# Gated-scan attention and Hadamard feed-forward layer with seven-product block multiplies

A Trainium2 kernel in Tile, and a series of changes to it. Each change is traced through the code, then its result is given.

For each of four batches the kernel normalizes `x`, forms gates and a scan in `attn_unit`, projects through `wo` in `attn_out`, and runs a gated feed-forward in `ffn_unit` and `ffn_out`. Every large product is done by `seven`, which issues the seven block products of `ORDER` on the TensorEngine and copies or adds their PSUM banks into SBUF tiles. `run` steps through a unit's products k = 0 to 6 and, after the steps that its tables name, traces deferred work: entries of `acts`, callbacks in `beside[k]`, and in `slot()` one entry of `fill`, while `scaled` is served at P2, P7 and P3, and `sums` there at the rate in `pace`. The rows of `w2` are Hadamard-transformed piece by piece through `w2_p` and stored to the scratch tensor `w2_h`; normalized rows go through the scratch `xnd` and are read back by `load_fold`. Data dependencies follow the order in which instructions are traced, and the TensorEngine and SP queues keep program order.

## The inputs

The reference program's inputs, by name, type and shape:

~~~text
L0_attn_hidden_states: float32 [4, 512, 512]
L0_attn_Wi: float32 [512, 512]
L0_attn_Wf: float32 [512, 512]
L0_attn_Wg: float32 [512, 512]
L0_attn_Wo: float32 [512, 512]
L0_attn_gnorm_w: float32 [512]
L0_ffn_W1: float32 [2048, 512]
L0_ffn_W2: float32 [512, 2048]
L0_ffn_W3: float32 [2048, 512]
~~~

## The kernel

This version passes the check below.

~~~python
from collections import deque
from contextlib import ExitStack
from functools import partial
import concourse.bass as bass
import concourse.tile as tile
from concourse import mybir
from concourse.bass import ts
from concourse.masks import make_identity
from concourse._compat import with_exitstack
F32 = mybir.dt.float32
AF = mybir.ActivationFunctionType
ALU = mybir.AluOpType
P = 128
EPS = 1e-5
A11, A12, A21, A22, S1, S2, S4 = range(7)
S3 = A21
B11, B21, B22, B12, T1, T2, T4 = range(7)
T3 = B12
W2 = 0, 4, 5, 3, 6, 2, 1
ORDER = (
    ("P1", A11, B11, "X", True),
    ("P2", A12, B21, "Y", True),
    ("P6", S2, T2, "X", False),
    ("P5", S1, T1, "Z", True),
    ("P7", S3, T3, "X", False),
    ("P3", S4, B22, "Z", False),
    ("P4", A22, T4, "X", False),
)
@with_exitstack
def kernel_body(
    ctx: ExitStack,
    tc: tile.TileContext,
    x: bass.AP,
    wi: bass.AP,
    wf: bass.AP,
    wg: bass.AP,
    wo: bass.AP,
    gnorm: bass.AP,
    w1: bass.AP,
    w2: bass.AP,
    w3: bass.AP,
    had: bass.AP,
    out: bass.AP,
):
    nc = tc.nc
    B, T, D = x.shape
    FF = w1.shape[1]
    NT = T // P
    ND = D // P
    NF = FF // P
    NJ = NF // 2
    NU = NF // 2
    NS = 2
    H = T // 2
    URGENT, SOON = 400, 200
    assert B == 4 and T == 512 and D == 512
    const = ctx.enter_context(tc.tile_pool(name="const", bufs=1))
    xpool = ctx.enter_context(tc.tile_pool(name="x", bufs=3))
    stream = ctx.enter_context(tc.tile_pool(name="stream", bufs=5))
    stream2 = ctx.enter_context(tc.tile_pool(name="stream2", bufs=4))
    work = ctx.enter_context(tc.tile_pool(name="work", bufs=1))
    small = ctx.enter_context(tc.tile_pool(name="small", bufs=2))
    psum = ctx.enter_context(tc.tile_pool(name="psum", bufs=8, space=bass.MemoryType.PSUM))
    scratch = ctx.enter_context(
        tc.tile_pool(name="scratch", bufs=1, space=bass.MemoryType.DRAM)
    )
    ctx.enter_context(
        tc.manual_schedule(engines={mybir.EngineType.PE, mybir.EngineType.SP})
    )
    def bank(name):
        return psum.tile([P, 2, H], F32, tag="ps", name=name)
    fill = deque()
    def slot():
        if fill:
            make = fill.popleft()
            if make is not None:
                make()
    beside = {}
    acts = deque()
    scaled = deque()
    sums = deque()
    pace = {}
    FULL, SLOW, NONE = (
        {"P2": a, "P7": b, "P3": c}
        for a, b, c in ((1, 1, 3), (0, 1, 1), (0, 0, 0))
    )
    pace.update(FULL)
    def run(products, dense):
        pieces = {0: 1, 2: 1, 3: 1, 5: 1, 6: 1} if dense else {0: 1, 3: 2}
        for k, make in enumerate(products):
            make()
            for _ in range(min(pieces.get(k, 0), len(acts))):
                with behind("copy"):
                    acts.popleft()()
            for other in beside.pop(k, ()):
                other()
            if dense or k in (1, 3, 5, 6):
                slot()
    def flush():
        while fill:
            slot()
    xs = {}
    def load_x(b):
        xs[b] = xpool.tile([P, NT, D], F32, tag="x", name=f"x_{b}")
        for i in range(NT):
            eng = nc.scalar if b == 0 else nc.sync
            last = eng.dma_start(out=xs[b][:, i, :], in_=x[b, ts(i, P), :])
        return last
    saved = {}
    def combine_left(t, eng, steps=(0, 1)):
        if 0 in steps:
            eng.tensor_add(t[:, S1], t[:, A21], t[:, A22])
            eng.tensor_sub(t[:, S2], t[:, S1], t[:, A11])
        if 1 not in steps:
            return
        eng.tensor_sub(t[:, S3], t[:, A11], t[:, A21])
        return eng.tensor_sub(t[:, S4], t[:, A12], t[:, S2])
    def combine_right(t, eng):
        eng.tensor_sub(t[:, T1], t[:, B12], t[:, B11])
        read["T2"] = eng.tensor_sub(t[:, T2], t[:, B22], t[:, T1])
        eng.tensor_sub(t[:, T3], t[:, B22], t[:, B12])
        eng.tensor_sub(t[:, T4], t[:, B21], t[:, T2])
    def kept(key, t):
        name = "_".join(map(str, key))
        saved[key] = scratch.tile([P, 7, H], F32, tag=name, name=f"s_{name}")
        nc.gpsimd.dma_start(out=saved[key], in_=t)
    def stream_tile(key, b, pool=stream):
        return pool.tile([P, 7, H], F32, tag="w", name="_".join(map(str, (*key, b))))
    def again(key, b, pool=stream):
        t = stream_tile(key, b, pool)
        nc.sync.dma_start(out=t, in_=saved[key])
        return t
    def weight(src, name, m, b):
        key = name, m
        if key in saved:
            return again(key, b).rearrange("p s (c f) -> p s c f", c=2)
        t = stream_tile(key, b)
        half = src.shape[1] // 2
        for h in range(2):
            cols = slice(h * half + m * P, h * half + (m + 1) * P)
            nc.sync.dma_start(
                out=t[:, 2 * h : 2 * h + 2].rearrange("p k (c f) -> p (k c) f", c=2),
                in_=src[:, cols].rearrange("(p c) f -> p c f", p=P),
            )
        uncombined.append((key, t))
        return t.rearrange("p s (c f) -> p s c f", c=2)
    uncombined = []
    def combine_weights(n=None, steps=(0, 1)):
        for _ in range(len(uncombined) if n is None else n):
            key, t = uncombined.pop(0)
            read["combined"] = combine_left(t, nc.vector, steps)
            if 1 in steps:
                kept(key, t)
            else:
                uncombined.append((key, t))
    attn_w, ffn_w = {}, {}
    def load_attn_w(b, u):
        if u < 2:
            attn_w[b, u] = weight(wi, "wi", u, b), weight(wf, "wf", u, b)
        else:
            attn_w[b, u] = weight(wg, "wg", 0, b), weight(wg, "wg", 1, b)
    def load_ffn_w(b, m):
        ffn_w[b, m] = weight(w1, "w1", m, b), weight(w3, "w3", m, b)
    h_sb = const.tile([P, P], F32, tag="had", name="had")
    nc.sync.dma_start(out=h_sb, in_=had)
    gn_sb = const.tile([P, ND], F32, tag="gn", name="gn")
    def load_constants():
        nc.gpsimd.dma_start(out=gn_sb, in_=gnorm.rearrange("(c p) -> p c", p=P))
    ident = const.tile([P, P], F32, tag="ident", name="ident")
    make_identity(nc, ident)
    half_t = const.tile([P, 1], F32, tag="half", name="half")
    nc.vector.memset(half_t, 0.5)
    unused_t = const.tile([P, 1], F32, tag="unused", name="unused")
    power_t = const.tile([P, NT], F32, tag="power", name="power")
    nc.vector.memset(power_t, -0.5)
    ones_t = const.tile([P, 1], F32, tag="ones", name="ones")
    nc.vector.memset(ones_t, 1.0)
    read = {}
    def behind(what):
        return tc.issue_after(read[what].ins)
    def inverse_root(mv, eps, name):
        n = mv.shape[1]
        r = small.tile([P, n], F32, tag="rs", name=f"rs_{name}", bufs=8)
        if isinstance(eps, float):
            read["rs"] = nc.vector.tensor_scalar(r, mv[:, :, 1], eps, None, ALU.add)
        else:
            nc.vector.tensor_add(r, mv[:, :, 1], eps)
        read["power"] = nc.gpsimd.tensor_tensor(r, r, power_t[:, 0:n], ALU.pow)
        return r
    xns, xnd = {}, {}
    ON_TENSOR = ("a", 0), ("a", 1)
    def normalize_tiles(b, name, i0, n, later=False):
        if (name, b) not in xns:
            xns[name, b] = work.tile(
                [P, NT, D], F32, tag="wide", name=f"xn_{name}_{b}", bufs=3
            )
        t = xns[name, b]
        st = small.tile([P, n, 6], F32, tag=f"st{n}", name=f"st_{name}_{b}_{i0}")
        mv = small.tile([P, n, 2], F32, tag=f"mv{n}", name=f"mv_{name}_{b}_{i0}")
        for k in range(n):
            nc.vector.bn_stats(st[:, k, :], xs[b][:, i0 + k, :])
            nc.vector.bn_aggr(mv[:, k, :], st[:, k, :])
        r = inverse_root(mv, EPS, f"{name}_{b}_{i0}")
        nb = small.tile([P, n], F32, tag="nb", name=f"nb_{name}_{b}_{i0}", bufs=8)
        def bias():
            read["nb"] = nc.vector.scalar_tensor_tensor(
                nb, mv[:, :, 0], -1.0, r, ALU.mult, ALU.mult
            )
        if later != "bias":
            bias()
        def apply(tiles=range(n)):
            if later == "bias":
                bias()
            for k in tiles:
                x_t, to = xs[b][:, i0 + k, :], t[:, i0 + k, :]
                if (name, b) not in ON_TENSOR:
                    x_t = x_t.rearrange("p (i a c) -> p i c a", c=ND, a=32)
                    to = to.rearrange("p (i c a) -> p i c a", c=ND, a=32)
                read["xn"] = nc.scalar.activation(
                    to, x_t, AF.Identity, bias=nb[:, k : k + 1], scale=r[:, k : k + 1]
                )
            if (name, b) not in ON_TENSOR:
                if (name, b) not in xnd:
                    xnd[name, b] = scratch.tile(
                        [NT, P, D], F32, tag=f"xn_{name}_{b}", name=f"xnd_{name}_{b}"
                    )
                if tiles[-1] == n - 1:
                    nc.gpsimd.dma_start(
                        out=xnd[name, b][i0 : i0 + n].rearrange("t p d -> p t d"),
                        in_=t[:, i0 : i0 + n, :],
                    )
        if later:
            return apply
        apply()
    def normalize_first():
        for i in range(NT):
            with ExitStack() as order:
                if i:
                    order.enter_context(behind("rs" if i == 1 else "nb"))
                apply = normalize_tiles(0, "a", i, 1, "bias")
                if i == NT - 1:
                    return apply
                apply()
            read["xn", i] = read["xn"]
    class OutputNorm:
        def __init__(self, b, y, eps, name):
            self.b, self.y, self.eps, self.name = b, y, eps, name
            self.st = small.tile([P, NT, 2, 6], F32, tag="sto", name=f"st_{name}_{b}")
            self.mv = small.tile([P, NT, 2], F32, tag="mvo", name=f"mv_{name}_{b}")
        def quarter(self, i, j, tiles=(0, 1)):
            for t in tiles:
                nc.vector.bn_stats(
                    self.st[:, 2 * i + t, j, :], self.y[:, i, t, ts(j, H)]
                )
        def half(self, i, then, at_once=False):
            b, mv = self.b, self.mv[:, 2 * i : 2 * i + 2]
            eps = self.eps if isinstance(self.eps, float) else self.eps[b][:, 2 * i : 2 * i + 2]
            name = f"{self.name}_{b}_{i}"
            with tc.high_priority(offset=SOON * i):
                for t in range(2):
                    nc.vector.bn_aggr(mv[:, t, :], self.st[:, 2 * i + t])
                r = inverse_root(mv, eps, name)
                nm = small.tile([P, 2], F32, tag="nb", name=f"nm_{name}", bufs=8)
                self.last = nc.vector.tensor_scalar(nm, mv[:, :, 0], -1.0, None, ALU.mult)
            def residual(t):
                x_t = xs[b][:, 2 * i + t, :]
                nc.vector.scalar_tensor_tensor(
                    x_t, self.y[:, i, t, :], r[:, t : t + 1], x_t, ALU.mult, ALU.add
                )
            def piece(t):
                y_t = self.y[:, i, t, :]
                nc.scalar.activation(y_t, y_t, AF.Identity, bias=nm[:, t : t + 1])
                if at_once and t == 0:
                    return
                for k in range(2) if at_once else (t,):
                    then(partial(residual, k), k)
            for t in range(2):
                if at_once:
                    with tc.high_priority(offset=SOON * i):
                        piece(t)
                else:
                    acts.append(partial(piece, t))
    xts = {}
    def transposes(b, name):
        xn = xns.pop((name, b))
        xt = work.tile([P, 7, 2, H], F32, tag="xt", name=f"xt_{name}_{b}", bufs=2)
        xts[name, b] = xt
        pt = []
        def make(h):
            if h == 0:
                pt.extend(bank(f"pt_{name}_{b}_{c}") for c in range(ND))
            for i in range(2 * h, 2 * h + 2):
                for c in range(ND):
                    nc.tensor.transpose(pt[c][:, h, ts(i % 2, P)], xn[:, i, c::ND], ident)
            with tc.high_priority(offset=URGENT):
                for c in range(ND):
                    to = xt[:, (B11, B12)[h] if c < 2 else (B21, B22)[h], c % 2, :]
                    if c % 2 and (h == 0 or (name, b) == ("a", 0)):
                        read["first"] = nc.scalar.copy(to, pt[c][:, h, :])
                    else:
                        read["xt"] = nc.vector.tensor_copy(to, pt[c][:, h, :])
                if h:
                    combine_right(xt, nc.vector)
        return [partial(make, h) for h in range(2)]
    folds = {}
    def load_fold(b, name, tag="wide"):
        G = T // 64
        if tag == "ht":
            t = [
                work.tile([P, G, P], F32, tag=tag, name=f"fold_{name}_{b}_{h}", bufs=4)
                for h in range(2)
            ]
        else:
            both = work.tile([P, 2, G, P], F32, tag=tag, name=f"fold_{name}_{b}", bufs=3)
            t = [both[:, h] for h in range(2)]
        folds[name, b] = t
        rows = xnd[name, b].rearrange("t p d -> (t p) d")
        for h in range(2):
            for i in range(4):
                nc.sync.dma_start(
                    out=t[h][ts(i, 32)],
                    in_=rows[ts(h, H), ts(i, P)].rearrange("(g q) k -> q g k", q=32),
                )
    def transpose_fold(b, name):
        fold = folds.pop((name, b))
        xt = work.tile([P, 7, 2, H], F32, tag="xt", name=f"xt_{name}_{b}", bufs=2)
        xts[name, b] = xt
        def make(h):
            if h == 2:
                combine_right(xt, nc.vector)
                return
            for c in range(ND):
                to = xt[:, (B11, B12)[h] if c < 2 else (B21, B22)[h], c % 2]
                nc.vector.transpose(
                    to.rearrange("p (g q) -> p g q", q=32), fold[h][:, :, ts(c, 32)]
                )
        return [partial(make, h) for h in range(3)]
    def seven(name, multiply, quarter, done=None, add=False, by_tile=False):
        ps = {}
        def make(what, a, bb, which, first):
            if first:
                ps[which] = bank(f"{which}_{name}")
            multiply(ps[which], a, bb, first)
            split = by_tile and what == "P4"
            q = {"P1": (0, 0), "P5": (1, 1), "P6": (0, 1), "P2": (0, 0), "P7": (1, 1),
                 "P3": (0, 1), "P4": (1, 0)}[what]
            to = quarter(*q)
            with tc.high_priority(offset=URGENT):
                if split:
                    for t in range(2):
                        nc.vector.tensor_add(to[:, t], ps[which][:, t], to[:, t])
                        done(*q, t)
                elif what in ("P2", "P7", "P3") or add:
                    read[what] = nc.vector.tensor_add(to, ps[which], to)
                else:
                    read["copy"] = nc.scalar.copy(to, ps[which])
            if what in ("P2", "P7", "P3", "P4") and done is not None and not split:
                done(*q)
            if what in ("P2", "P7", "P3") and not by_tile:
                while scaled and scaled[0][0] == 0:
                    acts.append(scaled.popleft()[1])
                for entry in scaled:
                    entry[0] -= 1
                for _ in range(min(pace[what], len(sums))):
                    with tc.issue_after(read[what].ins):
                        sums.popleft()()
        return [partial(make, *step) for step in ORDER]
    def project(ws, xt, name, after, dense=False):
        d = work.tile([P, 2, 2, T], F32, tag="d", name=f"d_{name}", bufs=2)
        def multiply(ps, a, bb, first):
            for n, w in enumerate(ws):
                for c in range(2):
                    nc.tensor.matmul(
                        ps[:, n, :], w[:, a, c, :], xt[:, bb, c, :],
                        start=first and n == 0 and c == 0, stop=c == 1,
                        skip_group_check=True,
                    )
        def done(i, j):
            if (i, j) == (1, 0):
                after(d)
        run(seven(name, multiply, lambda i, j: d[:, :, i, ts(j, H)], done), dense)
    def into_left(t, a, b2, c=None):
        to = t[:, 0:4] if c is None else t[:, 0:4, c]
        nc.vector.tensor_mul(
            to.rearrange("p (t k) f -> p k t f", t=2),
            a.rearrange("p k (t f) -> p k t f", t=2),
            b2.rearrange("p k (t f) -> p k t f", t=2),
        )
    os_, ogs, ves = {}, {}, {}
    def attn_unit(b, u, dense=False):
        def gates(d):
            v, gate = d[:, 0], d[:, 1]
            nc.scalar.activation(gate, gate, AF.Tanh, scale=0.5)
            nc.scalar.activation(v, v, AF.Silu)
            nc.vector.scalar_tensor_tensor(v, gate, 1.0, v, ALU.subtract, ALU.mult)
            nc.scalar.activation(gate, gate, AF.Identity, bias=half_t, scale=0.5)
            if u == 0:
                os_[b] = work.tile([P, 2, 2, T], F32, tag="o", name=f"o_{b}")
            def scan(h):
                nc.vector.tensor_tensor_scan(
                    os_[b][:, u, h, :], gate[:, h, :], v[:, h, :], 0.0, ALU.mult, ALU.add
                )
            def second():
                with behind("P7"), tc.high_priority(offset=URGENT):
                    scan(1)
            scan(0)
            beside.setdefault(4, []).append(second)
        def output_gate(d):
            o = os_[b]
            og = work.tile([P, 7, 2, H], F32, tag="og", name=f"og_{b}")
            for m in range(2):
                nc.scalar.activation(d[:, m], d[:, m], AF.Silu)
                with tc.high_priority(offset=SOON if b == 1 else 0):
                    into_left(og, o[:, m], d[:, m], m)
            with tc.high_priority(offset=SOON if b == 1 else 0):
                combine_left(og, nc.vector)
            ogs[b] = og
            def square(m):
                nc.scalar.activation(o[:, m], o[:, m], AF.Square)
                if m:
                    nc.vector.tensor_add(o[:, 0], o[:, 0], o[:, 1])
                    nc.vector.tensor_add(o[:, 0, 0], o[:, 0, 0], o[:, 0, 1])
            acts.insert(1, partial(square, 1))
            acts.appendleft(partial(square, 0))
        project(
            attn_w.pop((b, u)), xts["a", b], f"a_{b}_{u}", gates if u < 2 else output_gate,
            dense,
        )
    def squares(b):
        o = os_.pop(b)
        ss = psum.tile([P, NT], F32, tag="ps", name=f"ss_{b}")
        for i in range(NT):
            nc.tensor.matmul(
                ss[:, i : i + 1], o[:, 0, 0, ts(i, P)], ones_t, start=True, stop=True
            )
        ves[b] = small.tile([P, NT], F32, tag="ve", name=f"ve_{b}")
        nc.vector.tensor_scalar(ves[b], ss, EPS / D, 4 * EPS * EPS, ALU.mult, ALU.add)
    wo_t = {}
    def attn_out(b):
        y = {}
        w = wo_t[0] if b < 3 else [again(("wo", c), b, stream2) for c in range(2)]
        def multiply(ps, a, bb, first):
            og = ogs[b]
            if not y:
                y[0] = work.tile([P, 2, 2, D], F32, tag="wide", name=f"y_{b}", bufs=3)
            for t in range(2):
                for c in range(2):
                    nc.tensor.matmul(
                        ps[:, t, :], og[:, a, c, ts(t, P)], w[c][:, bb, :],
                        start=first and t == 0 and c == 0, stop=c == 1,
                        skip_group_check=True,
                    )
        def done(i, j):
            with tc.high_priority(offset=SOON):
                if (i, j) == (0, 0):
                    y[1] = OutputNorm(b, y[0], ves, "y")
                sums.append(partial(y[1].quarter, i, j))
                def norm(residual, t):
                    sums.append(residual)
                    if t == 0:
                        return
                    def scales():
                        apply = normalize_tiles(b, "f", 2 * i, 2, True)
                        scaled.extend([1, partial(apply, range(t, t + 1))] for t in range(2))
                    sums.append(scales)
                if j == 1 - i:
                    sums.append(partial(y[1].half, i, norm))
        steps = seven(f"y_{b}", multiply, lambda i, j: y[0][:, i, :, ts(j, H)], done)
        return steps[:4] + [partial(squares, b)] + steps[4:]
    hts, outs = {}, {}
    def ffn_unit(b, m, dense=False):
        def hidden(d):
            nc.scalar.activation(d[:, 0], d[:, 0], AF.Silu)
            ht = work.tile([P, 7, H], F32, tag="ht", name=f"ht_{b}_{m}", bufs=4)
            into_left(ht, d[:, 0], d[:, 1])
            combine_left(ht, nc.vector)
            hts[b, m] = ht
        project(ffn_w.pop((b, m)), xts["f", b], f"f_{b}_{m}", hidden, dense)
    down_w = {}
    def load_down_w(b, part):
        for m in range(part * NS, (part + 1) * NS):
            down_w[b, m] = again(("w2", m), b, stream2)
    def ffn_out(b, part):
        ms = range(part * NS, (part + 1) * NS)
        w = {m: down_w.pop((b, m)) for m in ms}
        def multiply(ps, a, bb, first):
            if b not in outs:
                outs[b] = work.tile([P, 2, 2, D], F32, tag="wide", name=f"f_{b}", bufs=3)
            for t in range(2):
                for m in ms:
                    nc.tensor.matmul(
                        ps[:, t, :], hts[b, m][:, a, ts(t, P)], w[m][:, W2[bb], :],
                        start=first and t == 0 and m == ms[0], stop=m == ms[-1],
                        skip_group_check=True,
                    )
        norm = {}
        end = b == B - 1 and ms[-1] == NU - 1
        held = []
        def done(i, j, tile=None):
            if not norm:
                norm[0] = OutputNorm(b, outs[b], EPS, "f")
            def store(residual, t):
                if not end:
                    sums.append(residual)
                    if t:
                        sums.append(partial(stores, range(2 * i, 2 * i + 2)))
                    return
                held.append(residual)
                if len(held) == NT:
                    with tc.issue_after(norm[0].last.ins):
                        for make in held:
                            make()
                    stores(range(NT))
            def stores(tiles):
                for t in tiles:
                    if b < B - 1:
                        eng = nc.gpsimd
                    else:
                        eng = nc.scalar if t == NT - 2 else nc.sync
                    eng.dma_start(out=out[b, ts(t, P), :], in_=xs[b][:, t, :])
            if not end:
                sums.append(partial(norm[0].quarter, i, j))
                if j == 1 - i:
                    sums.append(partial(norm[0].half, i, store))
                return
            with tc.high_priority(offset=SOON * i):
                norm[0].quarter(i, j, (0, 1) if tile is None else (tile,))
            if j == 1 - i and tile != 0:
                norm[0].half(i, store, True)
        return seven(
            f"po_{b}_{part}", multiply, lambda i, j: outs[b][:, i, :, ts(j, H)],
            done if ms[-1] == NU - 1 else None, add=part > 0, by_tile=end,
        )
    def load_wo():
        w = [stream_tile(("wo", c), 0, stream2) for c in range(2)]
        for c in range(2):
            for k, blocks in enumerate(((B11, B12), (B21, B22))):
                row = (2 * k + c) * P
                nc.sync.dma_start(
                    out=w[c][:, blocks[0] : blocks[1] + 1 : blocks[1] - blocks[0]],
                    in_=wo[row : row + P].rearrange("p (n f) -> p n f", n=2),
                )
        return w
    def scale_wo(w, c):
        for k, blocks in enumerate(((B11, B12), (B21, B22))):
            t = w[c][:, blocks[0] : blocks[1] + 1 : blocks[1] - blocks[0]]
            g = gn_sb[:, 2 * k + c : 2 * k + c + 1]
            nc.scalar.activation(t, t, AF.Identity, scale=g)
    def combine_wo(w):
        for c in range(2):
            combine_right(w[c], nc.vector)
            kept(("wo", c), w[c])
    w2_h = scratch.tile([P, NF, D], F32, tag="w2h", name="w2_h")
    w2_rows = w2.rearrange("(r p) f -> p r f", p=P)
    w2_quarters = w2.rearrange("(r u l) f -> l r u f", u=2, l=P // 2)
    HALVES = 4
    w2_p = []
    def chunks(j):
        r = NU * (j // 4) + j // 2 % 2 + 4 * (j % 2)
        return slice(r, r + 3, 2)
    def load_w2(pieces):
        for j in pieces:
            if j in (4, 5):
                t = stream2.tile([P, 3, D], F32, tag="w", name=f"w2p_{j}")
            else:
                t = work.tile([P, 3, D], F32, tag="ht", name=f"w2p_{j}", bufs=4)
            if j >= HALVES:
                for b, r in enumerate((chunks(j).start, chunks(j).start + 2)):
                    nc.sync.dma_start(
                        out=t[ts(b, P // 2), 0:2, :], in_=w2_quarters[:, r, :, :]
                    )
            else:
                rows = w2_rows[:, chunks(j), :]
                for k in ((0, 1), (1, 2)) if j == 0 else ((0, 2),):
                    nc.sync.dma_start(
                        out=t[:, k[0] : k[1], :], in_=rows[:, k[0] : k[1], :]
                    )
            w2_p.append(t)
    def transform_high(j, k):
        p = psum.tile([P, D], F32, tag="ps", name=f"h_{j}_{k}")
        t = w2_p[j]
        nc.tensor.matmul(p, h_sb, t[:, k, :], start=True, stop=True)
        nc.scalar.mul(t[:, k, :], p, 1.0 / FF**0.5)
    def butterfly_u(j):
        t = w2_p[j]
        nc.vector.tensor_add(t[:, 2], t[:, 0], t[:, 1])
        nc.vector.tensor_sub(t[:, 0], t[:, 0], t[:, 1])
    def transform_quarters(j):
        ps = [psum.tile([P, D], F32, tag="ps", name=f"h_{j}_{b}") for b in range(2)]
        t, Q = w2_p[j], P // 2
        for b, u in ((0, 0), (1, 1), (0, 1), (1, 0)):
            nc.tensor.matmul(
                ps[b][ts(u, Q)], h_sb[ts(b, Q), 0:Q], t[ts(b, Q), 0 if u else 2, :],
                start=True, stop=True,
            )
        for b in range(2):
            nc.scalar.mul(t[:, b, :], ps[b], 1.0 / FF**0.5)
    def butterfly_a(g):
        x, y = w2_p[2 * g], w2_p[2 * g + 1]
        nc.vector.tensor_add(x[:, 2], x[:, 0], y[:, 0])
        nc.vector.tensor_sub(y[:, 0], x[:, 0], y[:, 0])
        nc.vector.tensor_add(x[:, 0], x[:, 1], y[:, 1])
        nc.vector.tensor_sub(y[:, 1], x[:, 1], y[:, 1])
    def butterfly_b(g):
        x, y = w2_p[2 * g], w2_p[2 * g + 1]
        nc.vector.tensor_add(x[:, 1], x[:, 2], x[:, 0])
        nc.vector.tensor_sub(x[:, 2], x[:, 2], x[:, 0])
        nc.vector.tensor_sub(y[:, 2], y[:, 0], y[:, 1])
        nc.vector.tensor_add(y[:, 1], y[:, 0], y[:, 1])
        for k, t in enumerate((x, y)):
            nc.gpsimd.dma_start(out=w2_h[:, chunks(2 * g + k), :], in_=t[:, 1:3])
    low_w = {}
    def load_low(p):
        ms = range(p * NS, (p + 1) * NS)
        if p == 1:
            pair = work.tile([P, NS, 7, H], F32, tag="og", name="w2_23")
            tiles = [pair[:, k] for k in range(NS)]
        else:
            tiles = [stream_tile(("w2", m), 0, stream2) for m in ms]
        for n, k in ((1, 4), (0, 0)):
            for m, t in zip(ms, tiles):
                nc.sync.dma_start(
                    out=t[:, k : k + 2].rearrange("p k f -> p (k f)"),
                    in_=w2_h[:, n * NU + m, :],
                )
        for m, t in zip(ms, tiles):
            down_w[0, m] = low_w[m] = t
    def low_pair(p):
        x, y = (low_w[m] for m in range(p * NS, (p + 1) * NS))
        for k, to in ((4, 2), (0, 4)):
            nc.vector.tensor_add(x[:, to : to + 2], x[:, k : k + 2], y[:, k : k + 2])
            nc.vector.tensor_sub(y[:, to : to + 2], x[:, k : k + 2], y[:, k : k + 2])
    def low_tile(m):
        t = low_w[m]
        nc.vector.tensor_add(t[:, W2[B11]], t[:, 4], t[:, 2])
        nc.vector.tensor_sub(t[:, 4:6], t[:, 4:6], t[:, 2:4])
        nc.vector.scalar_tensor_tensor(
            t[:, W2[T2]], t[:, 3], -2.0, t[:, W2[B11]], ALU.mult, ALU.add
        )
        nc.scalar.mul(t[:, W2[T3]], t[:, 3], -2.0)
        nc.vector.tensor_sub(t[:, W2[T4]], t[:, W2[B21]], t[:, W2[T2]])
        nc.vector.tensor_sub(t[:, W2[T1]], t[:, W2[B22]], t[:, W2[T2]])
        kept(("w2", m), t)
    def low_step(k, what, make, at):
        def step():
            with behind(what):
                make(at)
        beside.setdefault(k, []).append(step)
    def warm_up():
        p = psum.tile([P, P], F32, tag="ps", name="warm")
        for _ in range(12):
            nc.tensor.matmul(p, ident, ident, start=True, stop=True)
    def high(j0, j1):
        return [partial(transform_high, j, k) for j in range(j0, j1) for k in range(2)]
    quarters = [partial(transform_quarters, j) for j in range(HALVES, NJ)]
    load_w2(range(0, 1))
    with tc.issue_after(load_x(0).ins):
        nc.scalar.activation(unused_t, half_t, AF.Silu)
    load_w2(range(1, 2))
    load_attn_w(0, 0)
    load_w2(range(2, 4))
    load_attn_w(0, 1)
    load_x(1)
    load_attn_w(0, 2)
    wo_t[0] = load_wo()
    warm_up()
    with tc.high_priority():
        last_tile = normalize_first()
    first, second = transposes(0, "a")
    with behind(("xn", 1)):
        for make in high(0, 1):
            make()
    with behind(("xn", 2)):
        first()
    with tc.high_priority(), behind("first"), behind("xt"):
        last_tile()
    with behind("xn"):
        for make in high(1, 2):
            make()
    later = uncombined[2:]
    del uncombined[2:]
    with behind("xt"):
        combine_weights(2, (0,))
    with behind("power"):
        load_constants()
    def second_half():
        second()
        with behind("T2"):
            combine_weights(2, (1,))
        uncombined.extend(later)
    fill.extend([second_half] + high(2, HALVES) + [None] * 2)
    attn_unit(0, 0, True)
    with behind("P2"):
        combine_weights(2)
        nc.vector.tensor_scalar(gn_sb, gn_sb, -1.0, None, ALU.mult)
        butterfly_a(0)
        butterfly_b(0)
    attn_unit(0, 1)
    with behind("P3"):
        with tc.high_priority(offset=URGENT):
            combine_weights(2)
        with tc.high_priority(offset=SOON):
            apply = [normalize_tiles(1, "a", i, 2, True) for i in (0, 2)]
    load_attn_w(1, 0)
    load_w2(range(HALVES, NJ))
    def behind_copy(*makes):
        with behind("copy"):
            for make in makes:
                make()
    fill.extend(
        [None, partial(behind_copy, *apply)] + transposes(1, "a")
    )
    for k, c in ((0, 0), (2, 1)):
        beside.setdefault(k, []).append(
            partial(behind_copy, partial(scale_wo, wo_t[0], c))
        )
    attn_unit(0, 2)
    load_attn_w(1, 1)
    load_x(2)
    def beside_copies(b, places):
        with behind("P7"):
            late = [normalize_tiles(b, "a", i, 2, True) for i in (0, 2)]
        for t, place in enumerate(places):
            yield place, partial(behind_copy, partial(late[t // 2], range(t % 2, t % 2 + 1)))
    def transpose_beside(b, name, places=((1, "P2"), (4, "P7"), (6, "P3"))):
        def step(make, what):
            with behind(what), tc.high_priority(offset=SOON):
                make()
        for make, (k, what) in zip(transpose_fold(b, name), places):
            beside.setdefault(k, []).append(partial(step, make, what))
    fill.extend([None] * 3 + attn_out(0) + quarters[-4:])
    for k, what, make, at in (
        (1, "P2", combine_wo, wo_t[0]),
        (4, "P7", butterfly_a, 1), (5, "P3", butterfly_b, 1),
        (6, "P3", butterfly_u, 4), (6, "P3", butterfly_u, 5),
    ):
        low_step(k, what, make, at)
    attn_unit(1, 0, True)
    for j in (6, 7):
        low_step(1, "P2", butterfly_u, j)
    low_step(6, "P3", butterfly_a, 2)
    load_attn_w(1, 2)
    for k, step in beside_copies(2, range(NT)):
        beside.setdefault(k, []).append(step)
    attn_unit(1, 1, True)
    load_fold(2, "a", "ht")
    load_attn_w(2, 0)
    transpose_beside(2, "a")
    pace.update(SLOW)
    attn_unit(1, 2)
    pace.update(FULL)
    pace["P2"] = 0
    load_attn_w(2, 1)
    fill.extend([None] * 3 + attn_out(1))
    for k, what, make, g in (
        (4, "P7", butterfly_b, 2), (5, "P3", butterfly_a, 3), (6, "P3", butterfly_b, 3)
    ):
        low_step(k, what, make, g)
    attn_unit(2, 0, True)
    load_attn_w(2, 2)
    def fold_beside():
        load_fold(0, "f", "ht")
        transpose_beside(0, "f", ((6, "P3"), (7, "P2"), (8, "P7")))
    beside.setdefault(4, []).append(fold_beside)
    pace.update(FULL)
    attn_unit(2, 1, True)
    load_ffn_w(0, 0)
    load_low(0)
    for k, to in ((7, 1), (8, 4)):
        beside.setdefault(to, []).extend(beside.pop(k))
    pace.update(NONE)
    attn_unit(2, 2)
    pace.update(SLOW)
    with behind("P7"):
        with tc.high_priority(offset=SOON + 100):
            combine_weights(2, (0,))
        with tc.high_priority(offset=SOON):
            combine_weights(2, (1,))
    LOW = {1: (0, "combined", 0), 3: (1, "P2", 2), 5: (2, "P2", 2), 6: (3, "P2", 2)}
    NEXT = (1, "f"), (3, "a"), (3, "f")
    for b in range(B):
        last = b == B - 1
        late = {}
        for m in range(NU):
            if b == 0 and m == 3:
                load_low(1)
            if b == 0 and m == 5:
                load_low(2)
            if m + 1 < NU:
                load_ffn_w(b, m + 1)
            if b == 0 and m == 5:
                load_low(3)
            if b == 0 and m in LOW:
                p, what, k = LOW[m]
                low_step(k, what, low_pair, p)
                for t in range(NS):
                    low_step(k + 1 + t, what, low_tile, NS * p + t)
            if m == 0 and b in (0, 2):
                fill.extend([None] * (4 if b else 2) + attn_out(2 if b == 0 else 3))
            if m and m % NS == 0:
                if last and m == NU - NS:
                    fill.extend([None] * 8)
                fill.extend([None] + ffn_out(b, m // NS - 1))
            if b and m % NS == 1:
                load_down_w(b, m // NS)
            if b == 1 and m == 3:
                load_x(3)
            if b == 1 and m == 4:
                late = dict(beside_copies(3, ((4, 3), (4, 5), (5, 0), (5, 3))))
            for (unit, k), step in late.items():
                if unit == m:
                    beside.setdefault(k, []).append(step)
            if m == 6 and not last:
                load_fold(*NEXT[b])
            if m == NU - 1 and not last:
                transpose_beside(*NEXT[b])
            ffn_unit(b, m)
            pace.update(FULL)
            with behind("P7"), tc.high_priority(offset=SOON):
                combine_weights()
        tail = ffn_out(b, NU // NS - 1)
        if b == 1:
            load_attn_w(3, 0)
            fill.extend([None] + tail)
            for u in range(3):
                if u < 2:
                    load_attn_w(3, u + 1)
                else:
                    load_ffn_w(2, 0)
                    transpose_beside(2, "f")
                if u == 1:
                    load_fold(2, "f", "ht")
                attn_unit(3, u)
        elif not last:
            load_ffn_w(b + 1, 0)
            fill.extend([None] + tail)
        else:
            fill.extend(tail)
            flush()
def kernel(**inputs):
    import numpy as _np
    import concourse.bacc as _bacc
    from concourse.bass_utils import run_bass_kernel_spmd as _run
    had = _np.ones((1, 1), _np.float32)
    while had.shape[0] < P:
        had = _np.block([[had, had], [had, -had]])
    given = {"x": inputs["L0_attn_hidden_states"]}
    for name in ("Wi", "Wf", "Wg", "Wo"):
        given[name] = _np.asarray(inputs[f"L0_attn_{name}"]).T
    given["gnorm"] = inputs["L0_attn_gnorm_w"]
    for name in ("W1", "W2", "W3"):
        given[name] = _np.asarray(inputs[f"L0_ffn_{name}"]).T
    given["had"] = had
    nc = _bacc.Bacc("TRN2", target_bir_lowering=False, num_devices=1)
    arrays, args = {}, []
    for name, a in given.items():
        a = _np.ascontiguousarray(a)
        arrays[f"in_{name}_dram"] = a
        args.append(
            nc.dram_tensor(f"in_{name}_dram", a.shape, mybir.dt.from_np(a.dtype), kind="ExternalInput").ap()
        )
    shape = tuple(inputs["L0_attn_hidden_states"].shape)
    args.append(nc.dram_tensor("out_0_dram", shape, F32, kind="ExternalOutput").ap())
    with tile.TileContext(nc) as tc:
        kernel_body(tc, *args)
    r = _run(nc, [arrays], core_ids=[0])
    return r.results[0]["out_0_dram"]
~~~

## The check

Each version is built for the chip and then run in the instruction-level simulator with its race detector on. The run must end, and the outputs must be finite and agree with the reference within bounds. A version can fail by a data race (a PSUM bank conflict among them), a semaphore race, a deadlock, NaN or inf, wrong values, a read of memory that it has not written, or a refusal by the build. The simulator fills memory that was never written with NaN and refuses most reads of bytes that still belong to an earlier tile. Tile gives a tile its slot at its first write; tiles of one tag take their slots in the order in which the code first writes them, while other ready work may be reordered; a deadlock over slots is found when the kernel is built.

## Change 1, to the kernel above

~~~diff
--- before.py
+++ after.py
@@ -553,7 +553,7 @@
     w2_h = scratch.tile([P, NF, D], F32, tag="w2h", name="w2_h")
     w2_rows = w2.rearrange("(r p) f -> p r f", p=P)
     w2_quarters = w2.rearrange("(r u l) f -> l r u f", u=2, l=P // 2)
-    HALVES = 4
+    HALVES = 2
     w2_p = []
     def chunks(j):
         r = NU * (j // 4) + j // 2 % 2 + 4 * (j % 2)
@@ -658,9 +658,9 @@
         nc.scalar.activation(unused_t, half_t, AF.Silu)
     load_w2(range(1, 2))
     load_attn_w(0, 0)
-    load_w2(range(2, 4))
     load_attn_w(0, 1)
     load_x(1)
+    load_w2(range(2, 4))
     load_attn_w(0, 2)
     wo_t[0] = load_wo()
     warm_up()
@@ -688,13 +688,17 @@
         with behind("T2"):
             combine_weights(2, (1,))
         uncombined.extend(later)
-    fill.extend([second_half] + high(2, HALVES) + [None] * 2)
+    fill.extend([second_half] + [None] * 6)
     attn_unit(0, 0, True)
     with behind("P2"):
         combine_weights(2)
         nc.vector.tensor_scalar(gn_sb, gn_sb, -1.0, None, ALU.mult)
         butterfly_a(0)
         butterfly_b(0)
+    with behind("P3"):
+        butterfly_u(2)
+        butterfly_u(3)
+    fill.extend([None] + quarters[:2])
     attn_unit(0, 1)
     with behind("P3"):
         with tc.high_priority(offset=URGENT):
@@ -702,7 +706,7 @@
         with tc.high_priority(offset=SOON):
             apply = [normalize_tiles(1, "a", i, 2, True) for i in (0, 2)]
     load_attn_w(1, 0)
-    load_w2(range(HALVES, NJ))
+    load_w2(range(4, NJ))
     def behind_copy(*makes):
         with behind("copy"):
             for make in makes:
@@ -728,7 +732,10 @@
                 make()
         for make, (k, what) in zip(transpose_fold(b, name), places):
             beside.setdefault(k, []).append(partial(step, make, what))
-    fill.extend([None] * 3 + attn_out(0) + quarters[-4:])
+    y_steps = attn_out(0)
+    fill.extend([None] * 3 + y_steps[:4])
+    fill.extend(quarters[-4:-3] + y_steps[4:6] + quarters[-3:-2] + y_steps[6:])
+    fill.extend(quarters[-2:])
     for k, what, make, at in (
         (1, "P2", combine_wo, wo_t[0]),
         (4, "P7", butterfly_a, 1), (5, "P3", butterfly_b, 1),
~~~

The change loads pieces 2 and 3 in the quarter layout, transforms them with `transform_quarters` during `attn_unit(0, 1)`, and interleaves the last four quarter transforms with the steps of `attn_out(0)`. Two things are to be checked: whether `butterfly_u` precedes `transform_quarters` for pieces 2 and 3, and whether both stores into `xnd["f", 0]` are traced before `load_fold(0, "f", "ht")` reads it.

With `HALVES = 2`, `quarters[:2]` are pieces 2 and 3. `butterfly_u(2)` and `butterfly_u(3)` are traced after `attn_unit(0, 0, True)`. The non-dense `attn_unit(0, 1)` calls `slot()` at k = 1, 3, 5 and 6, so `[None] + quarters[:2]` transforms the pieces at k = 3 and 5. The first place holds.

`attn_unit(1, 0, True)` drains seven `fill` entries, so in `attn_unit(1, 1, True)` P3 and P4 of `attn_out(0)` fall in the slots of k = 4 and 5. `sums` ends there as a residual, `quarter(1, 0)`, `half(1)`, a residual and `scales` of half 0. Under `SLOW`, `attn_unit(1, 2)` takes only two. `half(1)` is popped at P7 of `attn_unit(2, 0, True)`; its pieces at k = 5 and 6 queue its residuals and its `scales`.

In `attn_unit(2, 1, True)` that `scales` is popped in the slot of k = 2 and its entries wait in `scaled` with count 1. Half 0 is stored at k = 3. `fold_beside` runs at k = 4, so `load_fold` reads rows 256 to 511 of `xnd["f", 0]` before any store to them, and gets NaN.

Verdict: it produces NaN or inf.

Result: the version produced NaN or inf.

~~~text
NonfiniteError: xnd_f_0_1029 has 32768 nan elements, 100%
~~~

## Change 2, to the kernel above

~~~diff
--- before.py
+++ after.py
@@ -553,7 +553,7 @@
     w2_h = scratch.tile([P, NF, D], F32, tag="w2h", name="w2_h")
     w2_rows = w2.rearrange("(r p) f -> p r f", p=P)
     w2_quarters = w2.rearrange("(r u l) f -> l r u f", u=2, l=P // 2)
-    HALVES = 4
+    HALVES = 2
     w2_p = []
     def chunks(j):
         r = NU * (j // 4) + j // 2 % 2 + 4 * (j % 2)
@@ -658,9 +658,9 @@
         nc.scalar.activation(unused_t, half_t, AF.Silu)
     load_w2(range(1, 2))
     load_attn_w(0, 0)
-    load_w2(range(2, 4))
     load_attn_w(0, 1)
     load_x(1)
+    load_w2(range(2, 4))
     load_attn_w(0, 2)
     wo_t[0] = load_wo()
     warm_up()
@@ -688,13 +688,17 @@
         with behind("T2"):
             combine_weights(2, (1,))
         uncombined.extend(later)
-    fill.extend([second_half] + high(2, HALVES) + [None] * 2)
+    fill.extend([second_half] + [None] * 6)
     attn_unit(0, 0, True)
     with behind("P2"):
         combine_weights(2)
         nc.vector.tensor_scalar(gn_sb, gn_sb, -1.0, None, ALU.mult)
         butterfly_a(0)
         butterfly_b(0)
+    with behind("P3"):
+        butterfly_u(2)
+        butterfly_u(3)
+    fill.extend([None] + quarters[:2])
     attn_unit(0, 1)
     with behind("P3"):
         with tc.high_priority(offset=URGENT):
@@ -702,7 +706,7 @@
         with tc.high_priority(offset=SOON):
             apply = [normalize_tiles(1, "a", i, 2, True) for i in (0, 2)]
     load_attn_w(1, 0)
-    load_w2(range(HALVES, NJ))
+    load_w2(range(4, NJ))
     def behind_copy(*makes):
         with behind("copy"):
             for make in makes:
@@ -728,7 +732,7 @@
                 make()
         for make, (k, what) in zip(transpose_fold(b, name), places):
             beside.setdefault(k, []).append(partial(step, make, what))
-    fill.extend([None] * 3 + attn_out(0) + quarters[-4:])
+    fill.extend([None] * 3 + attn_out(0) + quarters[2:])
     for k, what, make, at in (
         (1, "P2", combine_wo, wo_t[0]),
         (4, "P7", butterfly_a, 1), (5, "P3", butterfly_b, 1),
@@ -738,7 +742,6 @@
     attn_unit(1, 0, True)
     for j in (6, 7):
         low_step(1, "P2", butterfly_u, j)
-    low_step(6, "P3", butterfly_a, 2)
     load_attn_w(1, 2)
     for k, step in beside_copies(2, range(NT)):
         beside.setdefault(k, []).append(step)
@@ -761,7 +764,7 @@
     def fold_beside():
         load_fold(0, "f", "ht")
         transpose_beside(0, "f", ((6, "P3"), (7, "P2"), (8, "P7")))
-    beside.setdefault(4, []).append(fold_beside)
+    beside.setdefault(2, []).append(fold_beside)
     pace.update(FULL)
     attn_unit(2, 1, True)
     load_ffn_w(0, 0)
~~~

The change moves pieces 2 and 3 to the quarter transform, deletes the `low_step` for `butterfly_a` of group 2, and registers `fold_beside` at step 2 instead of 4. Two things are to be checked: whether every group passes through `butterfly_a` before its `butterfly_b`, and whether both stores into `xnd["f", 0]` are traced before `load_fold(0, "f", "ht")` reads it.

Group 0 and group 1 keep their `butterfly_a` and `butterfly_b` calls, and group 3 has both at k = 5 and 6 of `attn_unit(2, 0, True)`. For group 2 only `butterfly_b` at k = 4 is left. It reads blocks that `butterfly_u` and `transform_quarters` wrote, so wrong but finite numbers go into `w2_h`. This is a fault that only the final comparison with the reference would show.

`quarters[2:]` is pieces 4 to 7, so `fill` again has 15 entries. `half(1)` of `attn_out(0)` is popped at P3 of `attn_unit(1, 1, True)`, and its `scales` at P3 of `attn_unit(2, 0, True)`, which leaves two `scaled` entries with count 1. In `attn_unit(2, 1, True)` P2 lowers the count to 0, and P7 of `attn_out(1)`, in the slot of k = 1, moves both entries to `acts`. One is popped at k = 2. The other, which issues the store, is popped at k = 3.

`fold_beside` runs in `beside[2]`, before that. `load_fold` reads rows 256 to 511 of `xnd["f", 0]` while they are unwritten, and NaN is met during the run, ahead of any comparison.

Verdict: it produces NaN or inf.

Result: the version produced NaN or inf.

~~~text
NonfiniteError: xnd_f_0_970 has 32768 nan elements, 100%
~~~

## Change 3, to the kernel above

~~~diff
--- before.py
+++ after.py
@@ -553,7 +553,7 @@
     w2_h = scratch.tile([P, NF, D], F32, tag="w2h", name="w2_h")
     w2_rows = w2.rearrange("(r p) f -> p r f", p=P)
     w2_quarters = w2.rearrange("(r u l) f -> l r u f", u=2, l=P // 2)
-    HALVES = 4
+    HALVES = 2
     w2_p = []
     def chunks(j):
         r = NU * (j // 4) + j // 2 % 2 + 4 * (j % 2)
@@ -658,9 +658,9 @@
         nc.scalar.activation(unused_t, half_t, AF.Silu)
     load_w2(range(1, 2))
     load_attn_w(0, 0)
-    load_w2(range(2, 4))
     load_attn_w(0, 1)
     load_x(1)
+    load_w2(range(2, 4))
     load_attn_w(0, 2)
     wo_t[0] = load_wo()
     warm_up()
@@ -688,13 +688,17 @@
         with behind("T2"):
             combine_weights(2, (1,))
         uncombined.extend(later)
-    fill.extend([second_half] + high(2, HALVES) + [None] * 2)
+    fill.extend([second_half] + [None] * 6)
     attn_unit(0, 0, True)
     with behind("P2"):
         combine_weights(2)
         nc.vector.tensor_scalar(gn_sb, gn_sb, -1.0, None, ALU.mult)
         butterfly_a(0)
         butterfly_b(0)
+    with behind("P3"):
+        butterfly_u(2)
+        butterfly_u(3)
+    fill.extend([None] + quarters[:2])
     attn_unit(0, 1)
     with behind("P3"):
         with tc.high_priority(offset=URGENT):
@@ -702,7 +706,7 @@
         with tc.high_priority(offset=SOON):
             apply = [normalize_tiles(1, "a", i, 2, True) for i in (0, 2)]
     load_attn_w(1, 0)
-    load_w2(range(HALVES, NJ))
+    load_w2(range(4, NJ))
     def behind_copy(*makes):
         with behind("copy"):
             for make in makes:
~~~

The change sets `HALVES` to 2, loads pieces 2 and 3 later in the quarter layout, and transforms them with `transform_quarters` during `attn_unit(0, 1)`. Two things are to be checked: whether pieces 2 and 3 each pass through `butterfly_u`, `transform_quarters` and `butterfly_a(1)` in that order, and whether `quarters[:2]` and `quarters[-4:]` together cover pieces 2 to 7 exactly once.

Pieces 2 and 3 are loaded after `load_x(1)` but ahead of `load_attn_w(0, 2)`, and `j >= HALVES` gives them the quarter layout. `butterfly_u(2)` and `butterfly_u(3)` are traced after `attn_unit(0, 0, True)`, whose seven slots use up `[second_half] + [None] * 6`. `attn_unit(0, 1)` takes slots at k = 1, 3, 5 and 6, so the two transforms run at k = 3 and 5. `butterfly_a(1)` is at k = 4 of `attn_unit(1, 0, True)`. The order holds, and `fill` is empty before the next four entries are queued.

`quarters` runs over `range(HALVES, NJ)`, that is 2 to 7, six entries. `quarters[:2]` is 2 and 3, `quarters[-4:]` is 4 to 7, and `high(0, 1)` and `high(1, 2)` cover 0 and 1, the only pieces in the whole-chunk layout.

Each transform writes `ps[b][ts(u, Q)]`, partitions 0 to 63 or 64 to 127. The Trainium skill's PSUM page limits what a starting matmul clears to the quadrants it writes, so neither half disturbs the other.

Verdict: it passes the check.

Result: the version passed the check.

## Change 4, to the kernel above

~~~diff
--- before.py
+++ after.py
@@ -77,7 +77,6 @@
                 make()
     beside = {}
     acts = deque()
-    scaled = deque()
     sums = deque()
     pace = {}
     FULL, SLOW, NONE = (
@@ -104,8 +103,7 @@
         xs[b] = xpool.tile([P, NT, D], F32, tag="x", name=f"x_{b}")
         for i in range(NT):
             eng = nc.scalar if b == 0 else nc.sync
-            last = eng.dma_start(out=xs[b][:, i, :], in_=x[b, ts(i, P), :])
-        return last
+            eng.dma_start(out=xs[b][:, i, :], in_=x[b, ts(i, P), :])
     saved = {}
     def combine_left(t, eng, steps=(0, 1)):
         if 0 in steps:
@@ -170,7 +168,6 @@
     make_identity(nc, ident)
     half_t = const.tile([P, 1], F32, tag="half", name="half")
     nc.vector.memset(half_t, 0.5)
-    unused_t = const.tile([P, 1], F32, tag="unused", name="unused")
     power_t = const.tile([P, NT], F32, tag="power", name="power")
     nc.vector.memset(power_t, -0.5)
     ones_t = const.tile([P, 1], F32, tag="ones", name="ones")
@@ -357,10 +354,6 @@
             if what in ("P2", "P7", "P3", "P4") and done is not None and not split:
                 done(*q)
             if what in ("P2", "P7", "P3") and not by_tile:
-                while scaled and scaled[0][0] == 0:
-                    acts.append(scaled.popleft()[1])
-                for entry in scaled:
-                    entry[0] -= 1
                 for _ in range(min(pace[what], len(sums))):
                     with tc.issue_after(read[what].ins):
                         sums.popleft()()
@@ -461,7 +454,7 @@
                         return
                     def scales():
                         apply = normalize_tiles(b, "f", 2 * i, 2, True)
-                        scaled.extend([1, partial(apply, range(t, t + 1))] for t in range(2))
+                        acts.extend(partial(apply, range(t, t + 1)) for t in range(2))
                     sums.append(scales)
                 if j == 1 - i:
                     sums.append(partial(y[1].half, i, norm))
@@ -541,13 +534,12 @@
                     in_=wo[row : row + P].rearrange("p (n f) -> p n f", n=2),
                 )
         return w
-    def scale_wo(w, c):
-        for k, blocks in enumerate(((B11, B12), (B21, B22))):
-            t = w[c][:, blocks[0] : blocks[1] + 1 : blocks[1] - blocks[0]]
-            g = gn_sb[:, 2 * k + c : 2 * k + c + 1]
-            nc.scalar.activation(t, t, AF.Identity, scale=g)
-    def combine_wo(w):
+    def prepare_wo(w):
         for c in range(2):
+            for k, blocks in enumerate(((B11, B12), (B21, B22))):
+                t = w[c][:, blocks[0] : blocks[1] + 1 : blocks[1] - blocks[0]]
+                g = gn_sb[:, 2 * k + c : 2 * k + c + 1]
+                nc.vector.tensor_scalar(t, t, g, -1.0, ALU.mult, ALU.mult)
             combine_right(w[c], nc.vector)
             kept(("wo", c), w[c])
     w2_h = scratch.tile([P, NF, D], F32, tag="w2h", name="w2_h")
@@ -652,17 +644,16 @@
             nc.tensor.matmul(p, ident, ident, start=True, stop=True)
     def high(j0, j1):
         return [partial(transform_high, j, k) for j in range(j0, j1) for k in range(2)]
-    quarters = [partial(transform_quarters, j) for j in range(HALVES, NJ)]
     load_w2(range(0, 1))
-    with tc.issue_after(load_x(0).ins):
-        nc.scalar.activation(unused_t, half_t, AF.Silu)
+    load_x(0)
     load_w2(range(1, 2))
     load_attn_w(0, 0)
     load_w2(range(2, 4))
     load_attn_w(0, 1)
+    load_w2(range(4, 6))
     load_x(1)
+    load_w2(range(6, NJ))
     load_attn_w(0, 2)
-    wo_t[0] = load_wo()
     warm_up()
     with tc.high_priority():
         last_tile = normalize_first()
@@ -688,35 +679,36 @@
         with behind("T2"):
             combine_weights(2, (1,))
         uncombined.extend(later)
-    fill.extend([second_half] + high(2, HALVES) + [None] * 2)
+    fill.extend([second_half] + high(2, NJ))
     attn_unit(0, 0, True)
     with behind("P2"):
         combine_weights(2)
-        nc.vector.tensor_scalar(gn_sb, gn_sb, -1.0, None, ALU.mult)
-        butterfly_a(0)
-        butterfly_b(0)
+        for g in range(2):
+            butterfly_a(g)
+            butterfly_b(g)
     attn_unit(0, 1)
     with behind("P3"):
         with tc.high_priority(offset=URGENT):
             combine_weights(2)
         with tc.high_priority(offset=SOON):
             apply = [normalize_tiles(1, "a", i, 2, True) for i in (0, 2)]
+    with behind("P2"):
+        butterfly_a(2)
+    wo_t[0] = load_wo()
     load_attn_w(1, 0)
-    load_w2(range(HALVES, NJ))
+    while fill:
+        slot()
+    def wo_behind_sum():
+        with behind("P2"):
+            prepare_wo(wo_t[0])
     def behind_copy(*makes):
         with behind("copy"):
             for make in makes:
                 make()
-    fill.extend(
-        [None, partial(behind_copy, *apply)] + transposes(1, "a")
-    )
-    for k, c in ((0, 0), (2, 1)):
-        beside.setdefault(k, []).append(
-            partial(behind_copy, partial(scale_wo, wo_t[0], c))
-        )
+    fill.extend([wo_behind_sum, partial(behind_copy, *apply)] + transposes(1, "a"))
     attn_unit(0, 2)
+    load_x(2)
     load_attn_w(1, 1)
-    load_x(2)
     def beside_copies(b, places):
         with behind("P7"):
             late = [normalize_tiles(b, "a", i, 2, True) for i in (0, 2)]
@@ -728,17 +720,8 @@
                 make()
         for make, (k, what) in zip(transpose_fold(b, name), places):
             beside.setdefault(k, []).append(partial(step, make, what))
-    fill.extend([None] * 3 + attn_out(0) + quarters[-4:])
-    for k, what, make, at in (
-        (1, "P2", combine_wo, wo_t[0]),
-        (4, "P7", butterfly_a, 1), (5, "P3", butterfly_b, 1),
-        (6, "P3", butterfly_u, 4), (6, "P3", butterfly_u, 5),
-    ):
-        low_step(k, what, make, at)
+    fill.extend([None] * 3 + attn_out(0))
     attn_unit(1, 0, True)
-    for j in (6, 7):
-        low_step(1, "P2", butterfly_u, j)
-    low_step(6, "P3", butterfly_a, 2)
     load_attn_w(1, 2)
     for k, step in beside_copies(2, range(NT)):
         beside.setdefault(k, []).append(step)
@@ -761,7 +744,7 @@
     def fold_beside():
         load_fold(0, "f", "ht")
         transpose_beside(0, "f", ((6, "P3"), (7, "P2"), (8, "P7")))
-    beside.setdefault(4, []).append(fold_beside)
+    beside.setdefault(2, []).append(fold_beside)
     pace.update(FULL)
     attn_unit(2, 1, True)
     load_ffn_w(0, 0)
~~~

The change loads all `w2` pieces early, sends pieces 2 to 7 through `transform_high`, removes the `scaled` queue, merges the `wo` scaling into `prepare_wo`, and registers `fold_beside` at step 2. Two things are to be checked: whether both stores into `xnd["f", 0]` are traced before `load_fold(0, "f", "ht")`, and whether the layout `load_w2` gives each piece is the one `transform_high` expects.

`scales` puts both `apply` calls of a half straight into `acts`. For half 0 it is popped at P3 of `attn_unit(1, 2)`; `output_gate` then makes the queue square, apply, square, apply. `attn_unit(2, 0, True)` pops at k = 0, 2, 3 and 5, so the first store is traced at k = 5. At P3 there the `scales` of half 1 is popped too; its calls run at k = 6 and at k = 0 of `attn_unit(2, 1, True)`. `fold_beside` follows at k = 2, so the first place holds.

`HALVES` is still 4 and `load_w2` still branches on `if j >= HALVES:`. For pieces 4 to 7, partitions 0 to 63 of `t[:, 0:2]` hold the two 64-row halves of chunk r, and partitions 64 to 127 those of chunk r + 2. `transform_high` multiplies all of `h_sb` by `t[:, k, :]` and sums over 128 partitions, which needs one whole chunk per k. It gets half k of two chunks.

Nothing calls `butterfly_u` or `transform_quarters`. Chunks 8 to 15 of `w2_h` are finite but wrong, and every batch's down-projection uses them.

Verdict: it gives wrong values.

Result: the version gave wrong values.

~~~text
output 0 (4, 512, 512): relative error 4.096e-01 (under 2e-2 is asked for); farthest at (3, 259, 112): -2.2531423568725586 for 1.7146964073181152
~~~

## Change 5, to the kernel above

~~~diff
--- before.py
+++ after.py
@@ -728,7 +728,10 @@
                 make()
         for make, (k, what) in zip(transpose_fold(b, name), places):
             beside.setdefault(k, []).append(partial(step, make, what))
-    fill.extend([None] * 3 + attn_out(0) + quarters[-4:])
+    y_steps = attn_out(0)
+    fill.extend([None] * 3 + y_steps[:4])
+    fill.extend(quarters[-4:-3] + y_steps[4:6] + quarters[-3:-2] + y_steps[6:])
+    fill.extend(quarters[-2:])
     for k, what, make, at in (
         (1, "P2", combine_wo, wo_t[0]),
         (4, "P7", butterfly_a, 1), (5, "P3", butterfly_b, 1),
~~~

The change interleaves the last four `transform_quarters` calls with the later steps of `attn_out(0)` in `fill`, where they previously followed all of them. Two things are to be checked: whether pieces 4 and 5 are transformed before `butterfly_a(2)` at step 6 of `attn_unit(1, 1)`, and whether both stores into `xnd["f", 0]` are still traced before `load_fold(0, "f", "ht")` reads it.

`butterfly_u(4)` and `butterfly_u(5)` run at k = 6 of `attn_unit(1, 0, True)`, whose seven slots take the three `None` entries and `y_steps[:4]`. In `attn_unit(1, 1, True)` the transform of piece 4 takes the slot of k = 0 and that of piece 5 the slot of k = 3. `butterfly_a(2)` stands at k = 6, so the first place holds.

The two inserted transforms push P3 of `attn_out(0)` to k = 4 and P4 to k = 5. `half(1)` is queued only by P4, after the unit's last pop of `sums`. The unit ends with five entries: a residual, `quarter(1, 0)`, `half(1)`, a residual, `scales`. `SLOW` lets `attn_unit(1, 2)` take two. `half(1)` is popped at k = 4 of `attn_unit(2, 0, True)` and its pieces at k = 5 and 6.

In `attn_unit(2, 1, True)` the `scales` of half 1 is popped in the slot of k = 2, the store of half 0 is traced at k = 3, and `fold_beside` runs at k = 4. The `apply` calls of half 1 are still in `scaled`, so `load_fold` reads rows 256 to 511 of `xnd["f", 0]` unwritten, as NaN.

Verdict: it produces NaN or inf.

Result: the version produced NaN or inf.

~~~text
NonfiniteError: xnd_f_0_1019 has 32768 nan elements, 100%
~~~
